# A change to a kernel

A Trainium2 kernel in Tile for eight cores. Each change is traced through the code before it is run; then its result is given, and at the end why.

## The reference

~~~python
import numpy as np
import jax
import jax.numpy as jnp
def _softmax(x, axis=-1):
    return jax.nn.softmax(x, axis=axis)
def _gelu(x):
    return jax.nn.gelu(x, approximate=True)
def _silu(x):
    return jax.nn.silu(x)
def _sigmoid(x):
    return jax.nn.sigmoid(x)
def _layernorm(x, axis=-1, eps=1e-05):
    m = jnp.mean(x, axis=axis, keepdims=True)
    v = jnp.var(x, axis=axis, keepdims=True)
    return (x - m) / jnp.sqrt(v + eps)
def _scatter_add(tgt, idx, src, axis=0):
    return tgt.at[idx].add(src)
def _segment_sum(src, seg, n):
    return jax.ops.segment_sum(src, seg, n)
kernel_name = 'mk_macaron_d1_jaxref_r8_3c8860'
def setup_float32(seed: int=0):
    np.random.seed(seed)
    _w = jnp.asarray
    def _L0_attn_setup():
        import jax, jax.numpy as jnp
        import numpy as np
        D_MODEL = 128
        NUM_HEADS = 16
        D_K = D_MODEL // NUM_HEADS
        B, S = (4, 256)
        key = jax.random.key(0)
        k1, k2, k3 = jax.random.split(key, 3)
        x = jax.random.normal(k1, (B, S, D_MODEL), dtype=jnp.float32)
        w_qkv = jax.random.normal(k2, (3, NUM_HEADS, D_K, D_MODEL), dtype=jnp.float32) / np.sqrt(D_MODEL)
        w_o = jax.random.normal(k3, (D_MODEL, D_MODEL), dtype=jnp.float32) / np.sqrt(D_MODEL)
        return {'x': x, 'w_qkv': w_qkv, 'w_o': w_o}
    _L0_attn_in = _L0_attn_setup()
    def _L0_ffn_setup():
        import jax, jax.numpy as jnp
        import numpy as np
        B, S, D, F, E = (4, 256, 128, 512, 8)
        key = jax.random.key(0)
        ks = jax.random.split(key, 7)
        s1 = 1.0 / np.sqrt(D)
        s2 = 1.0 / np.sqrt(F)
        x = jax.random.normal(ks[0], (B, S, D), dtype=jnp.float32)
        W1 = jax.random.uniform(ks[1], (E, D, F), jnp.float32, -s1, s1)
        b1 = jax.random.uniform(ks[2], (E, F), jnp.float32, -s1, s1)
        W2 = jax.random.uniform(ks[3], (E, F, D), jnp.float32, -s2, s2)
        b2 = jax.random.uniform(ks[4], (E, D), jnp.float32, -s2, s2)
        Wr = jax.random.uniform(ks[5], (D, E), jnp.float32, -s1, s1)
        br = jax.random.uniform(ks[6], (E,), jnp.float32, -s1, s1)
        return {'x': x, 'W1': W1, 'b1': b1, 'W2': W2, 'b2': b2, 'Wr': Wr, 'br': br}
    _L0_ffn_in = _L0_ffn_setup()
    _d = {'L0_attn_x': _L0_attn_in['x'], 'L0_attn_w_qkv': _L0_attn_in['w_qkv'], 'L0_attn_w_o': _L0_attn_in['w_o'], 'L0_ffn_W1': _L0_ffn_in['W1'], 'L0_ffn_b1': _L0_ffn_in['b1'], 'L0_ffn_W2': _L0_ffn_in['W2'], 'L0_ffn_b2': _L0_ffn_in['b2'], 'L0_ffn_Wr': _L0_ffn_in['Wr'], 'L0_ffn_br': _L0_ffn_in['br']}
    _x0 = _d['L0_attn_x']
    _d['L0_attn_x'] = jax.random.normal(jax.random.fold_in(jax.random.key(0), 1), (8, 512, 128), dtype=_x0.dtype)
    del _x0
    return _d
def reference_float32(L0_attn_x, L0_attn_w_qkv, L0_attn_w_o, L0_ffn_W1, L0_ffn_b1, L0_ffn_W2, L0_ffn_b2, L0_ffn_Wr, L0_ffn_br):
    def _L0_attn_ref(x, w_qkv, w_o):
        import jax, jax.numpy as jnp
        import numpy as np
        D_MODEL = 128
        NUM_HEADS = 16
        D_K = D_MODEL // NUM_HEADS
        B, S = (4, 256)
        seq_len = x.shape[-2]
        d_k = w_qkv.shape[-2]
        qkv = jnp.einsum('bsm,qhkm->qbhsk', x, w_qkv)
        Q, K, V = (qkv[0], qkv[1], qkv[2])
        scores = jnp.einsum('bhsk,bhtk->bhst', Q, K) / jnp.sqrt(jnp.asarray(d_k, x.dtype))
        causal = jnp.tril(jnp.ones((seq_len, seq_len), dtype=bool))
        scores = jnp.where(causal, scores, -jnp.inf)
        probs = jax.nn.softmax(scores, axis=-1)
        attn = jnp.einsum('bhst,bhtk->bhsk', probs, V)
        b, h, s, k = attn.shape
        attn_cat = jnp.transpose(attn, (0, 2, 1, 3)).reshape(b, s, h * k)
        return jnp.einsum('bsd,md->bsm', attn_cat, w_o)
    def _L0_ffn_ref(x, W1, b1, W2, b2, Wr, br):
        import jax, jax.numpy as jnp
        import numpy as np
        B, S, D, F, E = (4, 256, 128, 512, 8)
        b, s, d = x.shape
        e = Wr.shape[1]
        logits = x @ Wr + br
        idx = jnp.argmax(logits, axis=-1)
        probs = jax.nn.softmax(logits, axis=-1)
        gates = jnp.take_along_axis(probs, idx[..., None], axis=-1)[..., 0]
        xf = x.reshape(-1, d)
        idxf = idx.reshape(-1)
        gf = gates.reshape(-1)
        out = jnp.zeros_like(xf)
        for ei in range(e):
            h = jax.nn.gelu(xf @ W1[ei] + b1[ei], approximate=False)
            y = h @ W2[ei] + b2[ei]
            mask = (idxf == ei).astype(xf.dtype)
            out = out + y * (gf * mask)[:, None]
        return out.reshape(b, s, d)
    x = L0_attn_x
    x = x + 0.5 * _L0_ffn_ref(_layernorm(x, axis=-1), L0_ffn_W1, L0_ffn_b1, L0_ffn_W2, L0_ffn_b2, L0_ffn_Wr, L0_ffn_br)
    x = x + _L0_attn_ref(_layernorm(x, axis=-1), L0_attn_w_qkv, L0_attn_w_o)
    x = x + 0.5 * _L0_ffn_ref(_layernorm(x, axis=-1), L0_ffn_W1, L0_ffn_b1, L0_ffn_W2, L0_ffn_b2, L0_ffn_Wr, L0_ffn_br)
    return x
_drawn_inputs = setup_float32
def setup_float32(seed=0):
    import zlib
    import numpy as np
    out = dict(_drawn_inputs(seed))
    spreads = {}
    factors = {'L0_ffn_b1': 8.0, 'L0_ffn_b2': 8.0, 'L0_ffn_br': 4.507}
    for name, (base, spread) in spreads.items():
        noise = np.random.default_rng([zlib.crc32(name.encode()), seed]).standard_normal(out[name].shape)
        drawn = base * np.exp(spread * noise) if base else spread * noise
        out[name] = jnp.asarray(drawn.astype(out[name].dtype))
    for name, factor in factors.items():
        out[name] = (out[name] * factor).astype(out[name].dtype)
    return out
def setup_inputs():
    return {k: jnp.asarray(v).astype(jnp.bfloat16) for k, v in setup_float32(0).items()}
def reference(**inputs):
    out = reference_float32(**{k: v.astype(jnp.float32) for k, v in inputs.items()})
    return jax.tree.map(lambda v: v.astype(jnp.bfloat16), out)
~~~

## The kernel

This version passes the check below.

~~~python
from collections import deque
from concourse import bass, mybir
from concourse.libnrt import PhysicalAddress, get_dma_mask_from_physical, logical_to_physical_core_id
from concourse.masks import make_identity
F32 = mybir.dt.float32
BF16 = mybir.dt.bfloat16
ACT = mybir.ActivationFunctionType
ALU = mybir.AluOpType
AX = mybir.AxisListType
CORES = 8
T, D, H, DK, E, F = 512, 128, 16, 8, 8, 512
NT = T // 128
EPS = 1e-5
EXP_SET = "natural_log_exp_and_others"
def input_shard_spec():
    return {"L0_attn_x": (("core_a", "core_b", "hbm"), None, None)}
def kernel(tc, ins, outs):
    nc = tc.nc
    out = outs[0]
    with (
        tc.sbuf_pool(name="const", bufs=1) as const,
        tc.sbuf_pool(name="work", bufs=2) as work,
        tc.sbuf_pool(name="act", bufs=6) as act,
        tc.sbuf_pool(name="spare", bufs=2) as spare,
        tc.manual_schedule(engines={mybir.EngineType.PE, mybir.EngineType.Activation, mybir.EngineType.DVE,
                                    mybir.EngineType.Pool}),
    ):
        every = [const.tile([128, CORES, 2, D], BF16, name=f"every{i}") for i in range(2)]
        w1_sb = [const.tile([D, 4, 128, 4], BF16, name=f"w1_sb{i}") for i in range(2)]
        for i in range(2):
            nc.gpsimd.dma_start(out=w1_sb[i][D - 1:D, :, :, :].rearrange("p e f g -> p e (f g)"),
                                in_=ins["L0_ffn_b1"][:, :].rearrange("(e i) f -> i e f", i=2)[i:i + 1, :, :])
        wr_sb = const.tile([D, E], BF16, name="wr_sb")
        wr_raw = const.tile([D, E], BF16, name="wr_raw")
        x_bf = const.tile([128, 2, 2, D], BF16, name="x_bf")
        nc.scalar.dma_start(out=x_bf[:, 1, :, :],
                            in_=ins["L0_attn_x"][0, 256:512, :].rearrange("(p j) d -> p j d", j=2))
        nc.scalar.dma_start(out=wr_raw[:], in_=ins["L0_ffn_Wr"][:, :])
        nc.scalar.preload_act_table_set(EXP_SET)
        ident = const.tile([128, 128], BF16, name="ident")
        make_identity(nc, ident[:])
        drop = const.tile([128, 128], BF16, name="drop")
        nc.gpsimd.affine_select(out=drop[:], in_=ident[:], compare_op=ALU.is_ge, fill=-1.0, base=126,
                                pattern=[[0, 128]], channel_multiplier=-1)
        for t in every:
            nc.gpsimd.memset(t[:].bitcast(mybir.dt.uint32), 0)
        with tc.collective(replica_groups=[list(range(CORES))], shared_outs=[t[:] for t in every], sems=2) as cc:
            def send(i, final):
                for arm in tc.SwitchCoreId([mybir.EngineType.Pool], n=128):
                    me = arm.logical % CORES
                    base = arm.logical - me
                    ps = arm.pa.phys
                    pd = logical_to_physical_core_id(base, arm.node_id_4, trn_type="TRN2")
                    pa = PhysicalAddress.from_phys(pd)
                    if me == 0:
                        total = 0
                        for r in range(1, CORES):
                            pr = logical_to_physical_core_id(base + r, arm.node_id_4, trn_type="TRN2")
                            total += bin(get_dma_mask_from_physical(pr, pd)).count("1")
                        if i == 0:
                            cc.wait_entry_barrier(synchronizes=[t[:] for t in every])
                        cc.wait_inc(cc.sems[i], total, acquire=[every[i][:]])
                    else:
                        cc.remote_dma(
                            every[i][:, me, :, :],
                            final[:],
                            remote_sem=cc.sems[i],
                            pid=pa.pnc,
                            routing_id=pa.rid,
                            dma_engine_mask=get_dma_mask_from_physical(ps, pd),
                        )
                rows = slice(i * 256, (i + 1) * 256)
                nc.sync.dma_start(out=out[0, rows, :].rearrange("(p j) d -> p j d", j=2), in_=final[:])
                nc.sync.dma_start(out=out[1:, rows, :].rearrange("r (p j) d -> p r j d", j=2),
                                  in_=every[i][:, 1:, :, :])
            body(tc, ins, const, work, act, spare, ident, drop, w1_sb, wr_sb, wr_raw, x_bf, send)
def body(tc, ins, const, work, act, spare, ident, drop, w1_sb, wr_sb, wr_raw, x_bf, send):
    nc = tc.nc
    x, wqkv, wo = ins["L0_attn_x"], ins["L0_attn_w_qkv"], ins["L0_attn_w_o"]
    W1, W2, b2 = ins["L0_ffn_W1"], ins["L0_ffn_W2"], ins["L0_ffn_b2"]
    HT = 256
    w1_last = const.tile([128, E - 4, F], BF16, name="w1_last")
    w1_raw = const.tile([D, E, F], BF16, name="w1_raw")
    w2_sb = const.tile([128, E, 4, D], BF16, name="w2_sb")
    def load_w1(es):
        nc.sync.dma_start(out=w1_raw[:, es, :], in_=W1[es, :, :].rearrange("e d f -> d e f"))
    def load_w2(es):
        nc.sync.dma_start(out=w2_sb[:, es, :, :], in_=W2[es, :, :].rearrange("e (p g) d -> p e g d", p=128))
    def load_last(es):
        n = es.stop - es.start
        nc.sync.dma_start(out=w1_last[:, es.start - 4:es.stop - 4, :],
                          in_=W1[es, D - 1, :].unsqueeze(0).broadcast_to([128, n, F]))
    nc.sync.dma_start(out=x_bf[:, 0, :, :], in_=x[0, 0:HT, :].rearrange("(p j) d -> p j d", j=2))
    load_w1(slice(0, 1))
    load_w1(slice(1, 2))
    load_w1(slice(2, 4))
    nc.sync.dma_start(out=wr_sb[D - 1:D, :], in_=ins["L0_ffn_br"][:].unsqueeze(0))
    load_w2(slice(0, 2))
    load_w1(slice(4, 6))
    load_last(slice(4, 6))
    load_w2(slice(2, 4))
    load_w1(slice(6, 8))
    load_last(slice(6, 8))
    load_w2(slice(4, 6))
    load_w2(slice(6, 8))
    wqkv_rows = const.tile([128, 3, D], BF16, name="wqkv_rows")
    nc.sync.dma_start(out=wqkv_rows[:], in_=wqkv[:, :, :, :].rearrange("q h k m -> (h k) q m"))
    wo_rows = const.tile([D, D], BF16, name="wo_rows")
    nc.sync.dma_start(out=wo_rows[:], in_=wo[:, :])
    b2_sb = const.tile([128, 2, D], BF16, name="b2_sb")
    nc.vector.memset(b2_sb[:], 0.0)
    for j in range(2):
        nc.sync.dma_start(out=b2_sb[64 * j:64 * j + E, j, :], in_=b2[:, :])
    gate_pad = [const.tile([128, 2, 64], BF16, name=f"gate_pad{i}") for i in range(2)]
    gate_turn = [0]
    zeros = const.tile([128, 512], BF16, name="zeros")
    nc.vector.memset(zeros[:].bitcast(mybir.dt.uint32), 0)
    eps_t = const.tile([128, 1], F32, name="eps_t")
    nc.vector.memset(eps_t[:], EPS)
    xf = [const.tile([128, 2, D], BF16, name=f"xf{i}") for i in range(4)]
    for t in xf:
        nc.vector.memset(t[:, :, D - 1:D], 1.0)
    order = const.tile([128, 2, E], F32, name="order")
    for e in range(E):
        nc.vector.memset(order[:, :, e], float(E - e))
    mhalf = const.tile([128, 2], F32, name="mhalf")
    nc.vector.memset(mhalf[:], -0.5)
    for t in gate_pad:
        nc.vector.memset(t[:], 0.0)
    ones = const.tile([128, 128], BF16, name="ones")
    hmask = const.tile([128, H, HT], BF16, name="hmask")
    v = const.tile([128, NT, H, DK + 1], BF16, name="v")
    nc.gpsimd.memset(ones[:], 1.0)
    nc.gpsimd.memset(v[:, :, :, DK:DK + 1], 1.0)
    def build_hmask(c):
        part = hmask[:, 4 * c:4 * c + 4, :]
        nc.gpsimd.affine_select(out=part, in_=ones[:, 0:4].unsqueeze(2).broadcast_to([128, 4, HT]),
                                compare_op=ALU.is_ge, fill=0.0, base=-4 * DK * c,
                                pattern=[[-DK, 4], [0, HT]], channel_multiplier=1)
        nc.gpsimd.affine_select(out=part, in_=part, compare_op=ALU.is_ge, fill=0.0, base=4 * DK * c + DK - 1,
                                pattern=[[DK, 4], [0, HT]], channel_multiplier=-1)
    wqkv_t = const.tile([D, 3, D], BF16, name="wqkv_t")
    wo_t = const.tile([D, D], BF16, name="wo_t")
    q_t = [const.tile([128, HT], BF16, name=f"q_t{i}") for i in range(2)]
    qm = [const.tile([128, H, HT], BF16, name=f"qm{i}") for i in range(2)]
    k_t = [const.tile([128, HT], BF16, name=f"k_t{i}") for i in range(2)]
    class Half:
        pass
    halves = [Half(), Half()]
    final = [const.tile([128, 2, D], BF16, name=f"final{i}") for i in range(2)]
    with (
        tc.psum_pool(name="psum", bufs=1) as psum,
    ):
        pool = [work, act]
        banks = psum.tile([128, 8, 512], F32, name="banks")
        pso = banks[:, 7, :]
        free = [[2, 5, 6]]
        turns = [0, 0]
        third = [False]
        def new_big(n):
            if third[0]:
                third[0] = False
                return banks[:, 5:7, :].rearrange("p a b -> p (a b)")
            turns[0] += 1
            b = 3 * (turns[0] % 2)
            return banks[:, b:b + 3, :].rearrange("p a b -> p (a b)")[:, 0:n * HT]
        def new_py():
            if pool[0] is spare:
                return new_big(2).rearrange("p (a b c) -> p a b c", a=2, b=2)
            turns[1] += 1
            return banks[:, free[0][turns[1] % len(free[0])], :].rearrange("p (a b c) -> p a b c", a=2, b=2)
        def new_flat():
            return new_py().rearrange("p a b c -> p (a b c)")
        own = [True]
        def new_side():
            if pool[0] is spare or not own[0]:
                return new_py()
            return pso.rearrange("p (a b c) -> p a b c", a=2, b=2)
        def ln_stats(st, src):
            stats = pool[0].tile([128, 2, 6], F32, name="stats")
            st.mv = pool[0].tile([128, 2, 2], F32, name="mv")
            for j in range(2):
                nc.vector.bn_stats(stats[:, j, :], src[j])
            for j in range(2):
                nc.vector.bn_aggr(st.mv[:, j, :], stats[:, j, :])
        def ln_rstd(st, by_exp):
            st.rstd = pool[0].tile([128, 2], F32, name="rstd")
            if by_exp:
                lnv = pool[0].tile([128, 2], F32, name="lnv")
                nc.scalar.activation(lnv[:], st.mv[:, :, 1], ACT.Ln, bias=eps_t[:])
                nc.scalar.activation(st.rstd[:], lnv[:], ACT.Exp, scale=-0.5)
            else:
                nc.vector.tensor_scalar(st.rstd[:], st.mv[:, :, 1], EPS, None, op0=ALU.add)
                nc.gpsimd.tensor_tensor(st.rstd[:], st.rstd[:], mhalf[:], op=ALU.pow)
        def ln_apply(st, src, dst):
            st.xn = dst
            w = D if dst is None else D - 1
            if dst is None:
                st.xn = pool[0].tile([128, 2, D], BF16, name="xn")
            for j in range(2):
                nc.vector.tensor_scalar(st.xn[:, j, 0:w], src[j][:, 0:w], st.mv[:, j, 0:1], st.rstd[:, j:j + 1],
                                        op0=ALU.subtract, op1=ALU.mult)
        def ln_transpose(st):
            st.pt = pt = new_side().rearrange("p a b c -> p (a b c)")[:, 0:128].bitcast(BF16)
            for j in range(2):
                nc.tensor.transpose(pt[:, j * 128:(j + 1) * 128], st.xn[:, j, :], ident[:])
        def ln_evacuate(st, natural=False, on_act=False):
            pt = st.pt
            st.xnt = pool[0].tile([D, HT], BF16, name="xnt", bufs=4)
            if natural:
                (nc.scalar.copy if on_act else nc.vector.tensor_copy)(st.xnt[:].rearrange("d (p j) -> d j p", j=2),
                                      pt.rearrange("d (j p) -> d j p", j=2))
            else:
                nc.vector.tensor_copy(st.xnt[:], pt)
        def route_logits(st):
            st.pl = pl = new_side().rearrange("p a b c -> p (a b c)")[:, 0:2 * E].rearrange("p (j e) -> p j e", j=2)
            for j in range(2):
                nc.tensor.matmul(pl[:, j, :], st.xnt[:, j * 128:(j + 1) * 128], wr_sb[:], start=True, stop=True)
        def route_max(st):
            st.mx = pool[0].tile([128, 2], F32, name="mx")
            st.lm = pool[0].tile([128, 2, E], F32, name="lm")
            return [
                lambda: nc.vector.tensor_reduce(st.mx[:], st.pl, axis=AX.X, op=ALU.max),
                lambda: nc.vector.tensor_tensor(st.lm[:], st.pl, st.mx[:].unsqueeze(2).broadcast_to([128, 2, E]),
                                                op=ALU.subtract),
            ]
        def route_exp(st, by_tanh):
            st.ex = pool[0].tile([128, 2, E], F32, name="ex")
            if by_tanh:
                nc.scalar.activation(st.ex[:], st.lm[:], ACT.Tanh, scale=0.5)
            else:
                nc.scalar.activation(st.ex[:], st.lm[:], ACT.Exp)
        def route_gate(st, by_tanh):
            st.tw = pool[0].tile([128, 2, E], F32, name="tw")
            st.tm = pool[0].tile([128, 2], F32, name="tm")
            den = pool[0].tile([128, 2, E], F32, name="den")
            sm = pool[0].tile([128, 2], F32, name="sm")
            gt = pool[0].tile([128, 2], F32, name="gt")
            st.gate = pool[0].tile([128, 2, E], F32, name="gate")
            st.gp = gate_pad[gate_turn[0] % 2]
            gate_turn[0] += 1
            top = [
                lambda: nc.vector.scalar_tensor_tensor(st.tw[:], st.lm[:], 0.0, order[:], op0=ALU.is_ge, op1=ALU.mult),
                lambda: nc.vector.tensor_reduce(st.tm[:], st.tw[:], axis=AX.X, op=ALU.max),
                lambda: nc.vector.tensor_tensor(st.tw[:], st.tw[:], st.tm[:].unsqueeze(2).broadcast_to([128, 2, E]),
                                                op=ALU.is_equal),
            ]
            exp = [
                lambda: nc.vector.tensor_scalar(den[:], st.ex[:], -1.0, 1.0, op0=ALU.mult, op1=ALU.add),
                lambda: nc.vector.reciprocal(den[:], den[:]),
                lambda: nc.vector.scalar_tensor_tensor(st.ex[:], st.ex[:], 1.0, den[:], op0=ALU.add, op1=ALU.mult),
            ] if by_tanh else []
            exp += [
                lambda: nc.vector.tensor_reduce(sm[:], st.ex[:], axis=AX.X, op=ALU.add),
                lambda: nc.vector.reciprocal(gt[:], sm[:]),
            ]
            last = [
                lambda: nc.vector.scalar_tensor_tensor(st.gate[:], st.tw[:], 0.5,
                                                       gt[:].unsqueeze(2).broadcast_to([128, 2, E]),
                                                       op0=ALU.mult, op1=ALU.mult),
                lambda: nc.vector.tensor_copy(st.gp[:, :, 0:E], st.gate[:]),
            ]
            both = []
            for n in range(max(len(top), len(exp))):
                both += top[n:n + 1] + exp[n:n + 1]
            return both + last
        small = deque()
        def run(ops):
            for op in ops:
                op()
        def fill(n):
            while small and n:
                small.popleft()()
                n -= 1
        def gate_transpose(st):
            st.pg = new_side().rearrange("p a b c -> p (a b c)")[:, 0:64].bitcast(BF16)
            nc.tensor.transpose(st.pg, st.gp[:].rearrange("p j e -> p (j e)"), ident[:])
        def gate_evacuate(st, on_act=False):
            st.gatet = pool[0].tile([128, 128], BF16, name="gatet")
            (nc.scalar.copy if on_act else nc.vector.tensor_copy)(st.gatet[:], st.pg)
        def route_bias(st):
            st.py = py = new_py()[:, 0, :, :]
            for j in range(2):
                nc.tensor.matmul(py[:, j, :], st.gatet[:], b2_sb[:, j, :], start=True, stop=True)
        def add_bias(st, to=None):
            for j in range(2):
                dst = (to or st.acc)[j][:]
                nc.vector.tensor_tensor(dst, st.py[:, j, :], dst, op=ALU.add)
        def ffn_item(st, e, src, out=None):
            box = {}
            def front():
                ph = new_big(4).rearrange("p (a b) -> p a b", a=4)
                for b in range(4):
                    nc.tensor.matmul(ph[:, b, :], w1_sb[e % 2][:, e // 2, :, b], st.xnt[:], start=True, stop=True)
                ht = pool[1].tile([128, 4, HT], BF16, name="ht")
                if out is not None and e == E - 1:
                    for j in range(2):
                        js = slice(j * 128, (j + 1) * 128)
                        nc.scalar.activation(ht[:, :, js], ph[:, :, js], ACT.Gelu)
                else:
                    nc.scalar.activation(ht[:], ph, ACT.Gelu)
                box["ht"] = ht
            def back():
                ht = box["ht"]
                py = new_py()[:, 0, :, :]
                box["py"] = py = [py[:, 0, :], py[:, 1, :]]
                if out is not None and e == E - 1:
                    py[1] = new_py()[:, 0, 0, :]
                for j in range(2):
                    for b in range(4):
                        nc.tensor.matmul(py[j], ht[:, b, j * 128:(j + 1) * 128], w2_sb[:, e, b, :],
                                         start=(b == 0), stop=(b == 3))
            def gather():
                py = box["py"]
                if e == 0:
                    st.acc = [pool[0].tile([128, D], F32, name=f"acc{j}", bufs=4) for j in range(2)]
                old = src() if e == 0 else acc_of(st)
                for j in range(2):
                    dst = out[j] if out is not None and e == E - 1 else st.acc[j][:]
                    nc.vector.scalar_tensor_tensor(dst, py[j], st.gate[:, j, e:e + 1], old[j],
                                                   op0=ALU.mult, op1=ALU.add)
                    fill(2)
            return front, back, gather
        def project_qk(st, i):
            pq = new_side().rearrange("p a b c -> p a (b c)")
            for q in range(2):
                nc.tensor.matmul(pq[:, q, :], wqkv_t[:, q, :], st.xnt[:], start=True, stop=True)
            st.pq = pq
        def evacuate_q(st, i):
            (nc.vector.tensor_copy if i else nc.scalar.copy)(q_t[i][:], st.pq[:, 0, :])
        def evacuate_k(st, i):
            (nc.vector.tensor_copy if i else nc.scalar.copy)(k_t[i][:], st.pq[:, 1, :])
        def project_v(st, i):
            pv = new_side()[:, 0, :, :]
            for j in range(2):
                nc.tensor.matmul(pv[:, j, :], st.xnt[:, j * 128:(j + 1) * 128], wqkv_t[:, 2, :], start=True, stop=True)
            st.pv = pv
        def evacuate_v(st, i):
            pv = st.pv
            nc.vector.tensor_copy(v[:, 2 * i:2 * i + 2, :, 0:DK], pv.rearrange("p j (h k) -> p j h k", k=DK))
        def head_masks(i, c, parts=1):
            n = 4 // parts
            for h in range(4 * c, 4 * c + 4, n):
                hs = slice(h, h + n)
                nc.vector.tensor_tensor(qm[i][:, hs, :], hmask[:, hs, :],
                                        q_t[i][:].unsqueeze(1).broadcast_to([128, n, HT]), op=ALU.mult)
        def head_masks_pool(i, c):
            part = qm[i][:, 4 * c:4 * c + 4, :]
            nc.gpsimd.affine_select(out=part, in_=q_t[i][:].unsqueeze(1).broadcast_to([128, 4, HT]),
                                    compare_op=ALU.is_ge, fill=0.0, base=-4 * DK * c,
                                    pattern=[[-DK, 4], [0, HT]], channel_multiplier=1)
            nc.gpsimd.affine_select(out=part, in_=part, compare_op=ALU.is_ge, fill=0.0, base=4 * DK * c + DK - 1,
                                    pattern=[[DK, 4], [0, HT]], channel_multiplier=-1)
        def attn_items(i, first):
            st = halves[i]
            units = []
            w0, w1 = HT, HT // 2
            diag = [[(h, 2 * i, 0, w0) for h in range(4 * c, 4 * c + 4)]
                    + [(h, 2 * i + 1, 128, w1) for h in range(4 * c, 4 * c + 4)] for c in range(4)]
            past = [(h, tt, 0, w0) for h in range(H) for tt in range(2 * i)]
            past = [past[n:n + 6] for n in range(0, len(past), 6)]
            units = diag if i == 0 else past[0:1] + diag[0:2] + past[1:2] + diag[2:4] + past[2:6]
            ends = {(h, j): tt for chunk in units for h, tt, s0, _ in chunk for j in range(s0 // 128, 2)}
            st.po = None
            st.p = {}
            items = []
            for chunk in units:
                width = sum(w for _, _, _, w in chunk)
                def front(chunk=chunk, width=width):
                    sc = new_big(width // HT)
                    o = 0
                    for h, tt, s0, w in chunk:
                        nc.tensor.matmul(sc[:, o:o + w], k_t[tt // 2][:, (tt % 2) * 128:(tt % 2) * 128 + 128],
                                         qm[i][:, h, s0:s0 + w], start=True, stop=True)
                        o += w
                    p = pool[1].tile([128, 6 * HT], BF16, name="pexp")
                    nc.scalar.activation(p[:, 0:width], sc, ACT.Exp, scale=float(DK) ** -0.5)
                    st.p[id(chunk)] = p
                def causal(chunk=chunk):
                    p = st.p[id(chunk)]
                    for o, w in ((0, w0), (4 * w0, w1)):
                        view = p[:, o:o + 4 * w].rearrange("p (n w) -> p n w", n=4)[:, :, 0:128]
                        nc.gpsimd.affine_select(out=view, in_=view, compare_op=ALU.is_ge, fill=0.0, base=0,
                                                pattern=[[0, 4], [1, 128]], channel_multiplier=-1)
                def back(chunk=chunk):
                    p = st.p.pop(id(chunk))
                    if st.po is None:
                        st.po = pso.rearrange("p (a b c) -> p a b c", a=2, b=H)
                        st.first = True
                    o = 0
                    for h, tt, s0, w in chunk:
                        for j in range(s0 // 128, 2):
                            nc.tensor.matmul(st.po[:, j, h, 0:DK + 1], p[:, o:o + 128], v[:, tt, h, :],
                                             start=st.first, stop=(tt == ends[h, j]), skip_group_check=True)
                            st.first = False
                            o += 128
                if chunk[0][1] >= 2 * i:
                    at(first + len(items) + 1, "pre", causal)
                items.append((front, back, lambda: None))
            return items
        def attn_norm(st):
            st.po_sb = pool[0].tile([128, 2, H, DK + 1], F32, name="po_sb")
            nc.vector.tensor_copy(st.po_sb[:], st.po[:, :, :, 0:DK + 1])
            rec = pool[0].tile([128, 2, H], F32, name="rec")
            nc.vector.reciprocal(rec[:], st.po_sb[:, :, :, DK])
            st.at = pool[0].tile([128, 2, H, DK], BF16, name="at")
            nc.vector.tensor_tensor(st.at[:], st.po_sb[:, :, :, 0:DK],
                                    rec[:].unsqueeze(3).broadcast_to([128, 2, H, DK]), op=ALU.mult)
        def attn_transpose(st):
            st.pt = pt = new_flat()[:, 0:128].bitcast(BF16)
            for j in range(2):
                nc.tensor.transpose(pt[:, j * 128:(j + 1) * 128], st.at[:, j].rearrange("p h k -> p (h k)"), ident[:])
        def attn_evacuate(st, on_act=False):
            pt = st.pt
            st.att = pool[0].tile([128, HT], BF16, name="att")
            (nc.scalar.copy if on_act else nc.vector.tensor_copy)(st.att[:].rearrange("d (j p) -> d j p", j=2),
                                  pt.rearrange("d (p j) -> d j p", j=2))
        def attn_out(st):
            st.py = py = new_side()[:, 0, :, :]
            for j in range(2):
                nc.tensor.matmul(py[:, j, :], st.att[:, j * 128:(j + 1) * 128], wo_t[:], start=True, stop=True)
        def attn_residual(st):
            py = st.py
            st.x2 = [pool[0].tile([128, D], F32, name=f"x2{j}") for j in range(2)]
            for j in range(2):
                nc.vector.tensor_tensor(st.x2[j][:], py[:, j, :], st.acc[j][:], op=ALU.add)
        def acc_of(st):
            return [t[:] for t in st.acc]
        def x2_of(st):
            return [t[:] for t in st.x2]
        def fold(e):
            pw = new_flat()
            nc.tensor.matmul(pw, drop[:], w1_raw[:, e, :], start=True, stop=True)
            return pw
        def fold_evacuate(e, pw, gs=slice(0, 4)):
            nc.vector.tensor_copy(w1_sb[e % 2][0:D - 1, e // 2, :, gs],
                                  pw[0:D - 1, :].rearrange("d (p g) -> d p g", g=4)[:, :, gs])
        def fold_late(e, engine):
            dst = w1_sb[e % 2][0:D - 1, e // 2, :, :].rearrange("d p g -> d (p g)")
            engine.tensor_tensor(dst, w1_raw[0:D - 1, e, :], w1_last[0:D - 1, e - 4, :], op=ALU.subtract)
        def fold_router():
            pr = new_flat()[:, 0:E]
            nc.tensor.matmul(pr, drop[:], wr_raw[:], start=True, stop=True)
            nc.vector.tensor_copy(wr_sb[0:D - 1, :], pr[0:D - 1, :])
        def attn_weights():
            flat = pso[:, 0:256].bitcast(BF16)
            for q in range(3):
                nc.tensor.transpose(flat[:, q * 128:(q + 1) * 128], wqkv_rows[:, q, :], ident[:])
            nc.tensor.transpose(flat[:, 384:512], wo_rows[:], ident[:])
            halves[0].pw = flat
        def attn_weights_evacuate():
            flat = halves[0].pw
            nc.scalar.copy(wqkv_t[:].rearrange("m q k -> m (q k)"), flat[:, 0:384])
            nc.scalar.copy(wo_t[:], flat[:, 384:512])
        def keep_warm(n, warm):
            for _ in range(n):
                nc.tensor.matmul(warm, zeros[:, 0:128], zeros[:], start=True, stop=True)
        x0 = [[x_bf[:, i, j, :] for j in range(2)] for i in range(2)]
        keep_warm(5, pso)
        ln_stats(halves[0], x0[0])
        ln_rstd(halves[0], True)
        ln_stats(halves[1], x0[1])
        ln_rstd(halves[1], True)
        nc.scalar.preload_act_table_set("gelu_and_others")
        ln_apply(halves[0], x0[0], xf[0])
        first = fold(0)
        fold_evacuate(0, first, slice(0, 2))
        keep_warm(1, pso)
        ln_transpose(halves[0])
        ln_evacuate(halves[0])
        fold_evacuate(0, first, slice(2, 4))
        fold_evacuate(1, fold(1))
        A, B = halves
        items = []
        side = {}
        def at(step, when, fn):
            side.setdefault((step, when), []).append(fn)
        items += [ffn_item(A, e, lambda: x0[0]) for e in range(E)]
        items += [ffn_item(B, e, lambda: x0[1]) for e in range(E)]
        n_a = len(items)
        items += attn_items(0, n_a)
        n_b = len(items)
        items += attn_items(1, n_b)
        n_c = len(items)
        A2, B2 = Half(), Half()
        items += [ffn_item(A2, e, lambda: x2_of(A), [final[0][:, j, :] for j in range(2)]) for e in range(E)]
        n_d = len(items)
        items += [ffn_item(B2, e, lambda: x2_of(B), [final[1][:, j, :] for j in range(2)]) for e in range(E)]
        def qkv_side(i, s):
            st = halves[i]
            w = "mid" if i else "post"
            at(s, w, lambda: ln_stats(st, acc_of(st)))
            at(s, w, lambda: ln_rstd(st, i == 1))
            if i == 0:
                s -= 1
                at(s + 3, "pre", lambda: ln_apply(st, acc_of(st), None))
                at(s + 3, "post", lambda: ln_transpose(st))
                at(s + 4, "pre", lambda: ln_evacuate(st, True, True))
                at(s + 4, "post", lambda: project_qk(st, i))
                at(s + 5, "pre", lambda: evacuate_q(st, i))
                at(s + 5, "pre", lambda: evacuate_k(st, i))
                for c in range(2):
                    at(s + 5, "post", lambda c=c: head_masks_pool(i, c + 2))
                    at(s + 5 + c, "post", lambda c=c: head_masks(i, c))
                at(s + 7, "post", lambda: project_v(st, i))
                at(s + 8, "post", lambda: evacuate_v(st, i))
            else:
                at(s + 1, "pre", lambda: ln_apply(st, acc_of(st), None))
                at(s + 1, "mid", lambda: ln_transpose(st))
                at(s + 1, "mid", lambda: ln_evacuate(st, True))
                at(s + 2, "pre", lambda: project_qk(st, i))
                at(s + 2, "mid", lambda: evacuate_q(st, i))
                at(s + 2, "mid", lambda: head_masks(i, 0, 2))
                at(s + 2, "mid", lambda: evacuate_k(st, i))
                at(s + 3, "mid", lambda: project_v(st, i))
                at(s + 4, "pre", lambda: head_masks(i, 1))
                at(s + 4, "pre", lambda: evacuate_v(st, i))
                at(s + 5, "pre", lambda: head_masks(i, 2))
                at(s + 5, "pre", lambda: head_masks(i, 3))
        def route_side(st, s, by_tanh, how):
            at(s, "mid" if how == "early" else "post", lambda: route_logits(st))
            if how == "early":
                at(s, "post", lambda: run(route_max(st)))
                at(s, "post", lambda: route_exp(st, by_tanh))
                at(s, "post", lambda: fold_evacuate(3, fold(3)))
                at(s, "post", lambda: run(route_gate(st, by_tanh)))
                return
            at(s + 1, "pre", lambda: small.extend(route_max(st)))
            at(s + 1, "post", lambda: route_exp(st, by_tanh))
            at(s + 2, "pre", lambda: small.extend(route_gate(st, by_tanh)))
        def post_side(st, st2, s, i):
            if i == 0:
                at(s, "pre", items[n_b - 1][1])
                at(s, "pre", lambda: attn_norm(st))
                at(s + 1, "mid", lambda: attn_transpose(st))
                at(s + 1, "mid", lambda: attn_evacuate(st))
                at(s + 2, "fore", lambda: attn_out(st))
                at(s + 2, "fore", lambda: attn_residual(st))
                at(s + 2, "fore", lambda: ln_stats(st2, x2_of(st)))
                at(s + 2, "fore", lambda: ln_rstd(st2, False))
                at(s + 3, "mid", lambda: ln_apply(st2, x2_of(st), xf[2 + i]))
                at(s + 4, "fore", lambda: ln_transpose(st2))
                at(s + 4, "fore", lambda: ln_evacuate(st2))
                at(s + 5, "fore", lambda: route_logits(st2))
                at(s + 5, "fore", lambda: run(route_max(st2)))
                at(s + 5, "fore", lambda: route_exp(st2, False))
                at(s + 5, "fore", lambda: check_range(st, i))
                at(s + 6, "fore", lambda: sum_flag(st, i))
                at(s + 6, "fore", lambda: set_flag(st, i))
                at(s + 6, "fore", lambda: run(route_gate(st2, False)))
                return
            at(s, "pre", lambda: attn_norm(st))
            at(s + 1, "post", lambda: check_range(st, i))
            at(s + 3, "post", lambda: sum_flag(st, i))
            at(s + 4, "pre", lambda: set_flag(st, i))
            at(s + 1, "mid", lambda: free.__setitem__(0, [5]))
            at(s + 1, "post", lambda: attn_transpose(st))
            at(s + 2, "pre", lambda: attn_evacuate(st, True))
            at(s + 2, "post", lambda: attn_out(st))
            at(s + 3, "pre", lambda: attn_residual(st))
            at(s + 3, "pre", lambda: ln_stats(st2, x2_of(st)))
            at(s + 3, "pre", lambda: ln_rstd(st2, False))
            at(s + 4, "mid", lambda: ln_apply(st2, x2_of(st), xf[2 + i]))
            at(s + 5, "fore", lambda: ln_transpose(st2))
            at(s + 5, "fore", lambda: ln_evacuate(st2))
            route_side(st2, s + 5, True, "between")
        def bias_side(st, s):
            at(s, "post", lambda: gate_transpose(st))
            at(s + 1, "pre", lambda: gate_evacuate(st, st is B))
            at(s + 1, "post", lambda: route_bias(st))
            at(s + 2, "pre", lambda: add_bias(st))
        at(0, "post", fold_router)
        at(0, "post", lambda: fold_evacuate(2, fold(2)))
        route_side(A, 1, True, "early")
        at(3, "post", lambda: ln_apply(B, x0[1], xf[1]))
        at(5, "mid", lambda: ln_transpose(B))
        at(5, "post", lambda: ln_evacuate(B))
        for c in range(3):
            at(5, "post", lambda c=c: build_hmask(c))
        for e in range(4, E - 1):
            at(max(0, e - 5), "post", lambda e=e: fold_late(e, nc.gpsimd))
        at(4, "pre", lambda: fold_late(E - 1, nc.vector))
        at(9, "post", attn_weights)
        at(10, "post", attn_weights_evacuate)
        bias_side(A, 6)
        route_side(B, 7, True, "between")
        qkv_side(0, 11)
        at(11, "post", lambda: build_hmask(3))
        at(11, "pre", lambda: fill(-1))
        bias_side(B, 12)
        qkv_side(1, n_a + 1)
        post_side(A, A2, n_b + 2, 0)
        at(n_a + 1, "post", lambda: keep_warm(2, banks[:, 6, :]))
        at(n_a + 2, "mid", lambda: keep_warm(1, pso))
        at(n_c + 1, "post", lambda: keep_warm(2, new_flat()))
        at(n_c, "post", lambda: gate_transpose(A2))
        at(n_c, "post", lambda: gate_evacuate(A2))
        at(n_c + 1, "post", lambda: route_bias(A2))
        at(n_c + 1, "post", lambda: add_bias(A2, A.x2))
        post_side(B, B2, n_c + 2, 1)
        at(n_d + 3, "pre", lambda: fill(-1))
        bias_side(B2, n_d + 4)
        flag_i = const.tile([1, 2], mybir.dt.int32, name="flag_i")
        box = {}
        def check_range(st, i):
            den = st.po_sb[:, :, :, DK]
            lim = work.tile([128, 2, H], F32, name="lim")
            nc.vector.tensor_scalar(lim[:], den, 1e-20, 1e20, op0=ALU.max, op1=ALU.min)
            nc.vector.tensor_tensor(lim[:], lim[:], den, op=ALU.not_equal)
            st.bad = work.tile([128, 1], BF16, name="badcol")
            nc.vector.tensor_reduce(st.bad[:], lim[:].rearrange("p a b -> p (a b)"), axis=AX.X, op=ALU.max)
        def sum_flag(st, i):
            st.pf = banks[:, 6 + i, 511:512]
            nc.tensor.matmul(st.pf, ones[:], st.bad[:], start=True, stop=True)
        def set_flag(st, i):
            nc.vector.tensor_copy(flag_i[:, i:i + 1], st.pf[0:1, :])
        def load_flag(i):
            box[i] = nc.values_load(flag_i[0:1, i:i + 1], min_val=0, max_val=128)
        def exact_attention(st, i):
            w = (i + 1) * HT
            st.po = spare.tile([128, 2, H, 16], F32, name="po")
            with tc.For_i(0, H) as h:
                for j in range(2):
                    sc = new_flat()[:, 0:w]
                    for g in range(i + 1):
                        nc.tensor.matmul(sc[:, g * HT:(g + 1) * HT],
                                         qm[i][:, bass.ds(h, 1), j * 128:(j + 1) * 128].rearrange("p a b -> p (a b)"),
                                         k_t[g][:], start=True, stop=True)
                    ss = spare.tile([128, 2 * HT], F32, name="ss")
                    nc.vector.tensor_copy(ss[:, 0:w], sc)
                    nc.gpsimd.affine_select(out=ss[:, 0:w], in_=ss[:, 0:w], compare_op=ALU.is_ge, fill=-3e38,
                                            base=i * HT + j * 128, pattern=[[-1, w]], channel_multiplier=1)
                    mx = spare.tile([128, 1], F32, name="rowmax")
                    nc.vector.tensor_reduce(mx[:], ss[:, 0:w], axis=AX.X, op=ALU.max)
                    nc.vector.tensor_scalar(ss[:, 0:w], ss[:, 0:w], mx[:], None, op0=ALU.subtract)
                    p = spare.tile([128, 2 * HT], BF16, name="pe")
                    nc.scalar.activation(p[:, 0:w], ss[:, 0:w], ACT.Exp, scale=float(DK) ** -0.5)
                    nt = 2 * i + j + 1
                    pp = new_flat()[:, 0:256].bitcast(BF16)
                    for tt in range(nt):
                        nc.tensor.transpose(pp[:, tt * 128:(tt + 1) * 128], p[:, tt * 128:(tt + 1) * 128], ident[:])
                    pts = spare.tile([128, 2 * HT], BF16, name="pts")
                    nc.vector.tensor_copy(pts[:, 0:nt * 128], pp[:, 0:nt * 128])
                    pv = new_flat()[:, 0:DK + 1]
                    for tt in range(nt):
                        nc.tensor.matmul(pv, pts[:, tt * 128:(tt + 1) * 128],
                                         v[:, tt, bass.ds(h, 1), :].rearrange("p a b -> p (a b)"),
                                         start=(tt == 0), stop=(tt == nt - 1))
                    nc.vector.tensor_copy(st.po[:, j, bass.ds(h, 1), 0:DK + 1].rearrange("p a b -> p (a b)"), pv)
        def exact_ffn(st, src, i):
            st.acc = [spare.tile([128, D], F32, name=f"acc{j}") for j in range(2)]
            for j in range(2):
                nc.vector.tensor_copy(st.acc[j][:], src[j])
            with tc.For_i(0, 4) as e2:
                for o in range(2):
                    ph = new_big(4).rearrange("p (a b) -> p a b", a=4)
                    for b in range(4):
                        nc.tensor.matmul(ph[:, b, :],
                                         w1_sb[o][:, bass.ds(e2, 1), :, b].rearrange("p a b -> p (a b)"),
                                         st.xnt[:], start=True, stop=True)
                    ht = spare.tile([128, 4, HT], BF16, name="ht")
                    nc.scalar.activation(ht[:], ph, ACT.Gelu)
                    py = new_py()[:, 0, :, :]
                    for j in range(2):
                        for b in range(4):
                            nc.tensor.matmul(py[:, j, :], ht[:, b, j * 128:(j + 1) * 128],
                                             w2_pairs[:, bass.ds(e2, 1), o, b, :].rearrange("p a b -> p (a b)"),
                                             start=(b == 0), stop=(b == 3))
                    for j in range(2):
                        col = spare.tile([128, 1], F32, name="col")
                        nc.vector.tensor_copy(
                            col[:], st.gate[:].rearrange("p j (a o) -> p j a o", o=2)[:, j, bass.ds(e2, 1), o])
                        nc.vector.scalar_tensor_tensor(st.acc[j][:], py[:, j, :], col[:], st.acc[j][:],
                                                       op0=ALU.mult, op1=ALU.add)
            gate_transpose(st)
            gate_evacuate(st)
            route_bias(st)
            add_bias(st)
            for j in range(2):
                nc.vector.tensor_copy(final[i][:, j, :], st.acc[j][:])
        w2_pairs = w2_sb[:].rearrange("p (a o) g d -> p a o g d", o=2)
        def fallback(i):
            with tc.If(box[i] > 0):
                pool[:] = [spare, spare]
                st, st2 = Half(), Half()
                st.acc = halves[i].acc
                nc.scalar.preload_act_table_set(EXP_SET)
                exact_attention(st, i)
                attn_norm(st)
                attn_transpose(st)
                attn_evacuate(st)
                attn_out(st)
                attn_residual(st)
                ln_stats(st2, x2_of(st))
                ln_rstd(st2, True)
                ln_apply(st2, x2_of(st), xf[2 + i])
                ln_transpose(st2)
                ln_evacuate(st2)
                route_logits(st2)
                run(route_max(st2))
                route_exp(st2, False)
                run(route_gate(st2, False))
                nc.scalar.preload_act_table_set("gelu_and_others")
                if i == 0:
                    for dst, src in ((A2.xnt, st2.xnt), (A2.gate, st2.gate), (A2.gp, st2.gp),
                                     (A.x2[0], st.x2[0]), (A.x2[1], st.x2[1])):
                        nc.vector.tensor_copy(dst[:], src[:])
                else:
                    exact_ffn(st2, x2_of(st), i)
                pool[:] = [work, act]
        at(n_c - 2, "post", lambda: load_flag(0))
        at(n_c, "pre", lambda: fallback(0))
        at(n_d + 3, "pre", lambda: send(0, final[0]))
        at(n_d + 4, "pre", lambda: load_flag(1))
        backs = {}
        for n in range(len(items)):
            lag = 4 if n == n_a else 3 if n_a < n <= n_b + 5 else 2
            if n != n_b - 1:
                backs.setdefault(n + lag, []).append(n)
        tables = {n_a: EXP_SET, n_c: "gelu_and_others"}
        for s in range(len(items) + 2):
            own[0] = s < n_a + 1 or s > n_c + 2
            free[0] = [2, 5, 6] if s < n_a or s >= n_c else [6]
            if n_c <= s <= n_c + 2:
                free[0] = [2]
            if s == n_c + 3:
                free[0] = [7]
            third[0] = s == n_c + 2
            if s == n_a + 1:
                free[0] = [3 * ((turns[0] + 1) % 2) + 2]
            if s in tables:
                nc.scalar.preload_act_table_set(tables[s])
            for fn in side.get((s, "pre"), []):
                fn()
            turn = n_a <= s <= n_a + 1
            if s < len(items) and not turn:
                items[s][0]()
            for fn in side.get((s, "fore"), []):
                fn()
            for n in backs.get(s, []):
                items[n][1]()
            if s >= 3:
                items[s - 3][2]()
            if s - 2 in (n_a - 1, n_d + E - 1):
                items[s - 2][2]()
                items[s - 2] = items[s - 2][:2] + (lambda: None,)
            for fn in side.get((s, "mid"), []):
                fn()
            if turn:
                items[s][0]()
            for fn in side.get((s, "post"), []):
                fn()
        fallback(1)
        send(1, final[1])
~~~

## The check

Each version is built for the chip and then run in the instruction-level simulator with its race detector on. The run must end, and the outputs must be finite and agree with the reference within bounds. A version can fail by a data race, a semaphore race, a deadlock, NaN or inf, wrong values, a read of memory that it has not written, or a refusal by the build. The simulator fills memory that was never written with NaN and refuses most reads of bytes that still belong to an earlier tile. Tile gives a tile its slot at its first write; tiles of one tag take their slots in the order in which the code first writes them, while other ready work may be reordered; a deadlock over slots is found when the kernel is built.

## Change 1, to the kernel above

~~~diff
--- before.py
+++ after.py
@@ -331,7 +331,7 @@
         def evacuate_k(st, i):
             (nc.vector.tensor_copy if i else nc.scalar.copy)(k_t[i][:], st.pq[:, 1, :])
         def project_v(st, i):
-            pv = new_side()[:, 0, :, :]
+            pv = (new_side() if i else pso.rearrange("p (a b c) -> p a b c", a=2, b=2))[:, 0, :, :]
             for j in range(2):
                 nc.tensor.matmul(pv[:, j, :], st.xnt[:, j * 128:(j + 1) * 128], wqkv_t[:, 2, :], start=True, stop=True)
             st.pv = pv
@@ -566,7 +566,7 @@
             route_side(st2, s + 5, True, "between")
         def bias_side(st, s):
             at(s, "post", lambda: gate_transpose(st))
-            at(s + 1, "pre", lambda: gate_evacuate(st, st is B))
+            at(s + 1, "pre", lambda: gate_evacuate(st, st is B or st is A2))
             at(s + 1, "post", lambda: route_bias(st))
             at(s + 2, "pre", lambda: add_bias(st))
         at(0, "post", fold_router)
@@ -593,10 +593,7 @@
         at(n_a + 1, "post", lambda: keep_warm(2, banks[:, 6, :]))
         at(n_a + 2, "mid", lambda: keep_warm(1, pso))
         at(n_c + 1, "post", lambda: keep_warm(2, new_flat()))
-        at(n_c, "post", lambda: gate_transpose(A2))
-        at(n_c, "post", lambda: gate_evacuate(A2))
-        at(n_c + 1, "post", lambda: route_bias(A2))
-        at(n_c + 1, "post", lambda: add_bias(A2, A.x2))
+        bias_side(A2, n_c + 5)
         post_side(B, B2, n_c + 2, 1)
         at(n_d + 3, "pre", lambda: fill(-1))
         bias_side(B2, n_d + 4)
~~~

### Trace

1. The hunks.
 - `project_v`: for i = 0 the output moves from `new_side()` to `pso`, which is `banks[:, 7, :]`; for i = 1 nothing changes.
 - `bias_side`: A2's `gate_evacuate` goes to ScalarE, writing tag `gatet`.
 - Schedule: A2's four bias calls leave steps n_c and n_c+1. `bias_side(A2, n_c + 5)` replaces them, and the bias goes into `st.acc` instead of `A.x2`. The `new_py` turn counts shift.

2. Step numbers. Two FFN passes of 8 give n_a = 16. `attn_items(0, …)` adds 4 units, so n_b = 20. For i = 1 there are 32 past pairs, cut into 6 chunks, plus 4 diagonal units: 10 items, so n_c = 30. Then n_d = 38 and there are 46 items in all.

3. When does half 0's V projection live in bank 7? `qkv_side(0, 11)` runs `s -= 1`, so s = 10. `at(s + 7, "post", lambda: project_v(st, i))` is step 17 post, and `at(s + 8, "post", lambda: evacuate_v(st, i))` is step 18 post. The value must survive in bank 7, columns 0 to 255, from 17 post to 18 post. In the old code `own[0]` is `s < n_a + 1`, that is 17 < 17, false, so `new_side()` went to `new_py()`, with `free[0]` holding bank 2 or 5 at that step.

4. Does anything write `pso` in that window? The attention accumulator does not: item 16 has lag 4, so its back comes at step 20. But `at(n_a + 2, "mid", lambda: keep_warm(1, pso))` is step 18 mid. It issues `nc.tensor.matmul(warm, zeros[:, 0:128], zeros[:], start=True, stop=True)` with `warm` = all 512 columns of bank 7. The step loop runs "mid" callbacks before "post" callbacks, so this matmul is traced after `project_v` and before `evacuate_v`.

5. Could the copy still see V? TensorE is among the `manual_schedule` engines, and the Trainium skill's PSUM page says matmuls complete in program order and that a `first_mm` matmul overwrites. `start=True` therefore replaces columns 0 to 255 with zeros · zeros = 0. `evacuate_v` is traced later and depends on the latest write, the warm-up. It copies 0 into `v[:, 0:2, :, 0:DK]`. These accesses are ordered and every byte is written, within the same tile `banks`, so neither a race nor a stale-tile read follows.

6. What do zeros in `v` do? The ones column `DK` is set separately by `nc.gpsimd.memset(v[:, :, :, DK:DK + 1], 1.0)`, so denominators stay right and `check_range` sees a normal value; the fallback does not trigger on this account. For half 0, numerators are all 0, so `st.at` = 0, `attn_out` gives 0 and `x2` = `acc`. The whole attention term is missing for rows 0 to 255. For rows 256 to 511, tt = 0 and 1 contribute nothing to the numerator but still weigh in the denominator. V has entries of order 1 (normalised x times weights scaled by 1/sqrt(128)), and early rows average very few of them, so the loss is large. Routing in the second FFN then changes too. All finite.

7. Is A2's moved bias sound? `gate_transpose` at 35 post writes bank 7; `attn_residual(B)` read it at 35 pre. `sum_flag(B)`, also 35 post and registered later, writes only column 511, beyond columns 0 to 63. `gate_evacuate` at 36 pre reads bank 7 on ScalarE, and `set_flag` reads the same bank on VectorE. The PSUM page warns that read pairs collide, but both views belong to `banks`, for which Tile orders same-bank accesses of two engines. That closes it.

8. Is the new `acc` target alive? A2's `acc` is made in the gather of e = 0 at step 33. `add_bias` at 37 pre follows the gather of e = 3. The last gather, e = 7 at step 40, reads `acc` and writes `final[0]`, before `send(0, …)` at 41. The bias is included.

9. Is A2's gate pad still intact? Turns: A 0, B 1, A2 2 (pad 0), fallback(0) 3 (pad 1), B2 4 (pad 0). B2's gate operations are queued at 39 pre, after the transpose at 35. `route_bias` at 36 takes one of banks 2, 5, 6; items 34 and 35 take the neighbours in the rotation, so no live result is overwritten.

10. Weighing: the only fault found is the warm-up matmul zeroing half 0's V in bank 7. It occurs on every schedule, since all accesses are ordered. The ScalarE evacuation and late bias hold. The forecast is a run that ends with finite, wrong outputs.

Verdict before the run: it gives wrong values (chance of passing: 3 in 100).

### Result

The version gave wrong values.

~~~text
AssertionError: relative error 2.267777e-01 > 2e-2
assert 0.22677767331595733 < 0.02
~~~

## Trying a fix

Steps 4 to 6 found it: relative error 2.267777e-01 against 2e-2 is half 0's V zeroed in bank 7 by `keep_warm(1, pso)`. A repair must trace the warm-up after `evacuate_v`; moving it within step n_a + 2 keeps V in `pso` and the warm-up.

~~~diff
--- before.py
+++ after.py
@@ -592,5 +592,5 @@
         post_side(A, A2, n_b + 2, 0)
         at(n_a + 1, "post", lambda: keep_warm(2, banks[:, 6, :]))
-        at(n_a + 2, "mid", lambda: keep_warm(1, pso))
+        at(n_a + 2, "post", lambda: keep_warm(1, pso))
         at(n_c + 1, "post", lambda: keep_warm(2, new_flat()))
         bias_side(A2, n_c + 5)
~~~

`qkv_side(0, 11)` registers `evacuate_v` at step 18 post before this warm-up, so the copy reads V first and Tile makes the matmul wait for it. The first attention back into bank 7 comes at step 20 with `start=True`, so it stays clean. The wait follows trace order and closes no cycle. The remaining risk is a fault in A2's moved bias that the wrong V hid; its bank rotation and tile lifetimes appear sound. Chance of passing: 93 in 100.

The patched version passed the check.

The run confirms that the reordered warm-up cures the fault; the patched version was not run on a chip. V stays in `pso`, and the matmul is kept. Given up is its freedom to start before `evacuate_v` has read bank 7. Tracing `evacuate_v` at step 18 pre is another place to mend, not run. Nor must a repair reorder the two, as the text before the patch has it: a warm-up that leaves V's columns alone, in a free bank or in columns 256 to 511 of bank 7, would keep V as well. A2's moved bias passed together with this patch.

## Why change 1 failed

The deciding rule is the PSUM page's in the Trainium skill: a `first_mm` matmul overwrites the elements it writes, so a result must be copied out before the next such matmul on its columns. The old kernel had the same warm-up line; there V lay in bank 2 or 5. A chip would be harmed too, because matmuls complete in program order and the copy follows the warm-up (not run).

The trace in hindsight. The forecast was right, by the real cause. Steps 4 and 5 decided it, and they hold: being ordered, the overwrite gives wrong values instead of a race.

The recount agrees: n_a 16, n_b 20, n_c 30, n_d 38, 46 items; `gate_transpose(A2)` at 35, `add_bias` at 37 between the gathers of e = 3 and e = 7, `send` at 41.

The trace named no second fault. The patched version keeps the V projection in `pso`, the ScalarE `gate_evacuate` and `bias_side(A2, n_c + 5)`, and it passed, so the questions of steps 7 to 9 are settled for the simulator on these inputs. The size of the loss in step 6 was an estimate; the message does not give how the loss is spread over the rows.

To carry over. When a PSUM result is moved to another bank, list every write to that bank that is traced between the result and its evacuation, warm-up matmuls included, and compare their partitions and columns with the result's.
